# A change to a kernel

A Trainium2 kernel in Tile for eight cores. Each change is traced through the code before it is run; then its result is given, and at the end why.

## The inputs

From the reference program:

~~~python
kernel_name = 'mk_adj_ffn_d1_adj_r2_c0cf47'
_drawn_inputs = setup_float32
def setup_float32(seed: int=0):
    np.random.seed(seed)
    _w = jnp.asarray
    def _rec_inputs():
        import jax
        import jax.numpy as jnp
        _gk = jax.random.key(0)
        x = 7.22e-05 + 1 * jax.random.normal(jax.random.fold_in(_gk, 1), (64, 128, 512), jnp.float32)
        _a = jax.random.bernoulli(jax.random.fold_in(_gk, 2), 0.125, (64, 128, 128))
        _a = jnp.logical_or(_a, jnp.swapaxes(_a, -1, -2))
        _a = jnp.logical_or(_a, jnp.eye(128, dtype=bool))
        _af = _a.astype(jnp.float32)
        _af = _af * jax.random.uniform(jax.random.fold_in(_gk, 3), (64, 128, 128), jnp.float32, 0.05, 4.42607)
        adj = _af
        return (x, adj)
    x, adj = _rec_inputs()
    def _L0_gnn_setup():
        import jax, jax.numpy as jnp
        import numpy as np
        NUM_HEADS = 16
        key = jax.random.key(0)
        ks = jax.random.split(key, 7)
        B, N, D = (16, 256, 512)
        return {'x': jax.random.normal(ks[0], (B, N, D), dtype=jnp.float32), 'spatial_encoding': jax.random.normal(ks[1], (B, N, N), dtype=jnp.float32), 'edge_encoding': jax.random.normal(ks[2], (B, N, N), dtype=jnp.float32), 'Wq': jax.random.normal(ks[3], (D, D), dtype=jnp.float32) * D ** (-0.5), 'Wk': jax.random.normal(ks[4], (D, D), dtype=jnp.float32) * D ** (-0.5), 'Wv': jax.random.normal(ks[5], (D, D), dtype=jnp.float32) * D ** (-0.5), 'Wo': jax.random.normal(ks[6], (D, D), dtype=jnp.float32) * D ** (-0.5)}
    _L0_gnn_all = _L0_gnn_setup()
    _L0_gnn_in = {k: v for k, v in _L0_gnn_all.items() if k in ('Wq', 'Wk', 'Wv', 'Wo')}
    del _L0_gnn_all
    def _L0_ffn_setup():
        import jax, jax.numpy as jnp
        import numpy as np
        B, S, D, E, K = (4, 1024, 512, 8, 2)
        EPS, W_THRES, TEMP = (0.0001, 0.1, 1.0)
        key = jax.random.key(0)
        k1, k2, k3, k4, k5 = jax.random.split(key, 5)
        x = jax.random.normal(k1, (B, S, D), dtype=jnp.float32)
        gate_W = jax.random.normal(k2, (D, E), dtype=jnp.float32) * 0.02
        gate_b = jnp.zeros((E,), dtype=jnp.float32)
        expert_W = jax.random.normal(k3, (E, D, D), dtype=jnp.float32) * 0.02
        expert_b = jnp.zeros((E, D), dtype=jnp.float32)
        return {'x': x, 'gate_W': gate_W, 'gate_b': gate_b, 'expert_W': expert_W, 'expert_b': expert_b}
    _L0_ffn_all = _L0_ffn_setup()
    _L0_ffn_in = {k: v for k, v in _L0_ffn_all.items() if k in ('gate_W', 'gate_b', 'expert_W', 'expert_b')}
    del _L0_ffn_all
    return {'x': x, 'adj': adj, 'L0_gnn_Wq': _L0_gnn_in['Wq'], 'L0_gnn_Wk': _L0_gnn_in['Wk'], 'L0_gnn_Wv': _L0_gnn_in['Wv'], 'L0_gnn_Wo': _L0_gnn_in['Wo'], 'L0_ffn_gate_W': _L0_ffn_in['gate_W'], 'L0_ffn_gate_b': _L0_ffn_in['gate_b'], 'L0_ffn_expert_W': _L0_ffn_in['expert_W'], 'L0_ffn_expert_b': _L0_ffn_in['expert_b']}
def setup_float32(seed=0):
    import zlib
    import numpy as np
    out = dict(_drawn_inputs(seed))
    spreads = {'L0_ffn_gate_b': (0.0, 0.1), 'L0_ffn_expert_b': (0.0, 0.1)}
    factors = {}
    for name, (base, spread) in spreads.items():
        noise = np.random.default_rng([zlib.crc32(name.encode()), seed]).standard_normal(out[name].shape)
        drawn = base * np.exp(spread * noise) if base else spread * noise
        out[name] = jnp.asarray(drawn.astype(out[name].dtype))
    for name, factor in factors.items():
        out[name] = (out[name] * factor).astype(out[name].dtype)
    return out
def setup_inputs():
    return {k: jnp.asarray(v).astype(jnp.bfloat16) for k, v in setup_float32(0).items()}
~~~

## The kernel

This version passes the check below.

~~~python
import numpy as np
import ml_dtypes
from concourse import mybir
import concourse.bass as bass
from concourse.libnrt import (
    PhysicalAddress,
    get_dma_mask_from_physical,
    logical_to_physical_core_id,
)
BF = mybir.dt.bfloat16
F32 = mybir.dt.float32
U32 = mybir.dt.uint32
ALU = mybir.AluOpType
ACT = mybir.ActivationFunctionType
AX = mybir.AxisListType
ENG = mybir.EngineType
NB = 8
GROUPS = ()
CAP = 4
I32 = mybir.dt.int32
EPS = 1e-4
WTH = 0.1
def input_shard_spec():
    m = ("core_a", "core_b", "hbm")
    return {"x": (m, None, None), "adj": (m, None, None)}
def kernel(tc, ins, outs):
    nc = tc.nc
    out = outs[0]
    x, adj = ins["x"], ins["adj"]
    pid_sp = nc.sync.partition_id()
    is0 = pid_sp == 0
    bf = ml_dtypes.bfloat16
    ident_np = np.eye(128, dtype=np.float32).astype(bf)
    sel_np = np.zeros((128, 4, 128), np.float32)
    for i in range(4):
        for g in range(4):
            sel_np[32 * i + g, g, :] = 1.0
    blk_np = np.zeros((128, 32), np.float32)
    for p in range(128):
        blk_np[p, p % 32] = 2.0
    const_np = np.concatenate(
        [ident_np, blk_np.astype(bf), sel_np.reshape(128, 512).astype(bf)], axis=1
    )
    const_d = nc.inline_tensor(const_np)
    tri_np = np.concatenate(
        [np.triu(np.ones((128, 128), np.float32), 1), np.ones((128, 128), np.float32)], axis=1
    ).astype(bf)
    tri_d = nc.inline_tensor(tri_np)
    NTM = 2 * CAP + 7
    tl = np.arange(NTM, dtype=np.float32)
    row = np.concatenate([
        np.tile(128.0 * np.arange(CAP), 8),
        np.repeat(tl, 8),
        128.0 * CAP * np.arange(8),
        tl,
    ]).astype(np.float32)
    cf_d = nc.inline_tensor(np.tile(row, (128, 1)))
    NCF = row.shape[0]
    with (
        tc.tile_pool(name="cst", bufs=1) as cst,
        tc.tile_pool(name="sb", bufs=2) as sb,
        tc.tile_pool(name="small", bufs=2) as sm,
        tc.tile_pool(name="psS", bufs=1, space=bass.MemoryType.PSUM) as psS,
        tc.tile_pool(name="psM", bufs=1, space=bass.MemoryType.PSUM) as psM,
        tc.tile_pool(name="psF", bufs=1, space=bass.MemoryType.PSUM) as psF,
        tc.tile_pool(name="psT", bufs=1, space=bass.MemoryType.PSUM) as psT,
        tc.tile_pool(name="psO", bufs=1, space=bass.MemoryType.PSUM) as psO,
    ):
        const = cst.tile([128, 672], BF, name="const")
        xs = [cst.tile([128, 2, 512], BF, name=f"xs{p}") for p in range(4)]
        adjs = cst.tile([128, NB, 128], BF, name="adjs")
        adjR = [cst.tile([128, 4, 4, 128], BF, name=f"adjR{h}") for h in range(2)]
        adjT = [None] * NB
        wraw = [cst.tile([128, 4, 512], BF, name=f"wraw{i}") for i in range(3)]
        wraw.append(wraw[0])
        wT = [cst.tile([128, 4, 512], BF, name=f"wT{i}") for i in range(4)]
        ew = cst.tile([128, 4, 8 * 512], BF, name="ew")
        tri = cst.tile([128, 256], BF, name="tri")
        cf = cst.tile([128, NCF], F32, name="cf")
        zero = cst.tile([128, 512], BF, name="zero")
        recv = nc.dram_tensor("recv", [NB, 7, 128, 512], BF)
        class Group:
            pass
        groups = []
        for gi, (s0, ns) in enumerate(GROUPS):
            G = Group()
            G.i, G.s0, G.ns, G.nt = gi, s0, ns, 2 * ns + 7
            G.xd = nc.dram_tensor(f"xd{gi}", [8 * CAP * 128, 512], BF)
            G.yd = nc.dram_tensor(f"yd{gi}", [G.nt * 128, 512], BF)
            G.cum = [cst.tile([128, 8], BF, name=f"cum{gi}_{i}") for i in range(ns)]
            G.ohk = cst.tile([128, ns, 2, 8], F32, name=f"ohk{gi}")
            G.posk = cst.tile([128, ns, 2], F32, name=f"posk{gi}")
            G.wk = cst.tile([128, ns, 2], F32, name=f"wk{gi}")
            G.xb = [cst.tile([128, 512], F32, name=f"xb{gi}_{i}") for i in range(ns)]
            G.scat = []
            groups.append(G)
        eb = cst.tile([8, 512], BF, name="eb")
        gw = cst.tile([128, 4, 8], BF, name="gw")
        gb = cst.tile([1, 8], BF, name="gb")
        ones1 = cst.tile([1, 128], BF, name="ones1")
        xnT = [cst.tile([128, 4, 256], BF, name=f"xnT{p}") for p in range(2)] * 2
        QT = [cst.tile([128, 4, 256], BF, name=f"QT{p}") for p in range(3)]
        KT = [cst.tile([128, 4, 256], BF, name=f"KT{p}") for p in range(3)]
        QT.append(QT[0])
        KT.append(KT[0])
        V = [cst.tile([128, 16, 33], BF, name=f"V{b}") for b in range(NB)]
        negm = [cst.tile([128, 4, 32], BF, name=f"negm{i}") for i in range(2)]
        iota8 = cst.tile([128, 8], F32, name="iota8")
        nhalf = cst.tile([128, 2], F32, name="nhalf")
        tph = psT.tile([128, 2, 512], BF, name="tph")
        ob = psO.tile([128, 512], F32, name="ob")
        tn = [0]
        def tp_tile():
            tn[0] += 1
            return tph[:, tn[0] % 2, :]
        ident = const[:, 0:128]
        blk = const[:, 128:160].unsqueeze(1).to_broadcast([128, 4, 32])
        sel = const[:, 160:672].rearrange("p (g m) -> p g m", g=4)
        W = [ins["L0_gnn_Wq"], ins["L0_gnn_Wk"], ins["L0_gnn_Wv"], ins["L0_gnn_Wo"]]
        xr = x.rearrange("(p b) n d -> p n b d", b=2)
        def wload(eng, i):
            eng.dma_start(wraw[i][:], W[i].rearrange("(c p) d -> p c d", p=128))
        nc.gpsimd.memset(zero[:], 0.0)
        nc.sync.dma_start(xs[0][:], xr[0])
        nc.scalar.dma_start(const[:], const_d[:, :])
        wload(nc.sync, 0)
        wload(nc.scalar, 1)
        nc.sync.dma_start(xs[1][:], xr[1])
        nc.sync.dma_start(adjs[:], adj.rearrange("b n m -> n b m"))
        wload(nc.sync, 2)
        nc.sync.dma_start(xs[2][:], xr[2])
        nc.sync.dma_start(xs[3][:], xr[3])
        nc.sync.dma_start(tri[:], tri_d[:, :])
        nc.sync.dma_start(cf[:], cf_d[:, :])
        nc.sync.dma_start(gw[:], ins["L0_ffn_gate_W"].rearrange("(c p) e -> p c e", p=128))
        nc.sync.dma_start(gb[:], ins["L0_ffn_gate_b"].rearrange("(o e) -> o e", o=1))
        nc.sync.dma_start(eb[:], ins["L0_ffn_expert_b"][:, :])
        for e in range(8):
            nc.sync.dma_start(
                ew[:, :, e * 512:(e + 1) * 512],
                ins["L0_ffn_expert_W"][e].rearrange("(c p) f -> p c f", p=128),
            )
        for G in groups:
            for h in range(2):
                nc.sync.dma_start(
                    G.xd[h * 16 * 128:(h + 1) * 16 * 128, :]
                    .rearrange("(c p) d -> p c d", p=128),
                    zero[:].unsqueeze(1).to_broadcast([128, 16, 512]),
                )
        nc.gpsimd.memset(nhalf[:], -0.5)
        for t in negm:
            nc.vector.memset(t[:], 0.0)
        for b in range(NB):
            nc.gpsimd.memset(V[b][:, :, 32:33], 1.0)
        nc.gpsimd.memset(ones1[:], 1.0)
        nc.gpsimd.iota(iota8[:], pattern=[[1, 8]], base=0, channel_multiplier=0,
                       allow_small_or_imprecise_dtypes=True)
        with tc.collective(
            replica_groups=[list(range(8))], shared_outs=[recv[:, :, :, :]], sems=NB
        ) as cc:
            def ln_stats(srcs, tag):
                n = len(srcs)
                mv = sm.tile([128, n, 2], F32, name="mv", tag="mv" + tag)
                rs = sm.tile([128, n], F32, name="rs", tag="rs" + tag)
                for q, src in enumerate(srcs):
                    st = sm.tile([128, 6], F32, name="bnst", tag="bnst" + tag)
                    nc.vector.bn_stats(st[:], src)
                    nc.vector.bn_aggr(mv[:, q, :], st[:])
                nc.gpsimd.tensor_scalar(rs[:], mv[:, :, 1], 1e-5, None, op0=ALU.add)
                nc.gpsimd.tensor_tensor(rs[:], rs[:], nhalf[:, 0:n], op=ALU.pow)
                return mv, rs
            def ln_apply(dst, src, mv, rs, q):
                nc.vector.tensor_scalar(
                    dst, src, mv[:, q, 0:1], rs[:, q:q + 1],
                    op0=ALU.subtract, op1=ALU.mult,
                )
            def transpose4(dst, src, eng=None):
                ps = tp_tile().rearrange("p (k n) -> p k n", k=4)
                for k in range(4):
                    nc.tensor.transpose(ps[:, k, :], src[:, k * 128:(k + 1) * 128], ident)
                nc.scalar.copy(dst, ps)
            wn = [0]
            def wtrans(i):
                for hf in range(2):
                    ps = psS.tile([128, 2, 512], BF, name="wtp", tag=f"S{wn[0] % 4}")
                    for kk in range(2):
                        kd = 2 * hf + kk
                        for c in range(4):
                            nc.tensor.transpose(
                                ps[:, kk, c * 128:(c + 1) * 128],
                                wraw[i][:, c, kd * 128:(kd + 1) * 128], ident,
                            )
                    if wn[0] % 2:
                        nc.vector.tensor_copy(wT[i][:, 2 * hf:2 * hf + 2, :], ps[:])
                    else:
                        nc.scalar.copy(wT[i][:, 2 * hf:2 * hf + 2, :], ps[:])
                    wn[0] += 1
            def ln1(p):
                mv, rs = ln_stats([xs[p][:, q, :] for q in range(2)], "a")
                xns = []
                for q in range(2):
                    xn = sb.tile([128, 512], BF, name="xn", tag="xn")
                    ln_apply(xn[:], xs[p][:, q, :], mv, rs, q)
                    xns.append(xn)
                return [
                    (lambda q=q: transpose4(xnT[p][:, :, q * 128:(q + 1) * 128], xns[q]))
                    for q in range(2)
                ]
            def mm_tile(tag=None):
                if tag is None:
                    return psM.tile([128, 512], F32, name="mm", tag="mm")
                if tag == "ff":
                    return psF.tile([128, 512], F32, name="ff", tag="ff")
                return psS.tile([128, 512], F32, name="mms", tag=tag)
            def proj_qk(p, i, oo, tag="ff", dve=False):
                ps = mm_tile(tag)
                for q in range(2):
                    o = 2 * oo + q
                    for k in range(4):
                        nc.tensor.matmul(
                            ps[:, q * 256:(q + 1) * 256],
                            wT[i][:, k, o * 128:(o + 1) * 128],
                            xnT[p][:, k, :], start=(k == 0), stop=(k == 3),
                        )
                d = (QT, KT)[i][p][:, 2 * oo:2 * oo + 2, :]
                pr = ps[:].rearrange("p (q t) -> p q t", q=2)
                if dve:
                    nc.vector.tensor_scalar(
                        d, pr, 512.0 ** -0.5 if i == 0 else 1.0, None, op0=ALU.mult)
                else:
                    nc.scalar.activation(
                        d, pr, ACT.Copy, scale=512.0 ** -0.5 if i == 0 else 1.0)
            def proj_v(b, tag="ff"):
                ps = mm_tile(tag)
                p, q = divmod(b, 2)
                for k in range(4):
                    nc.tensor.matmul(
                        ps[:], xnT[p][:, k, q * 128:(q + 1) * 128], wT[2][:, k, :],
                        start=(k == 0), stop=(k == 3),
                    )
                nc.scalar.copy(V[b][:, :, 0:32], ps[:].rearrange("p (h d) -> p h d", h=16))
            def proj(p):
                r = []
                for i in range(2):
                    for oo in range(2):
                        r.append(lambda i=i, oo=oo: proj_qk(p, i, oo))
                for q in range(2):
                    r.append(lambda q=q: proj_v(2 * p + q))
                return r
            def adj_t(b, tag="ff"):
                ps = mm_tile(tag)
                for j in range(4):
                    for i in range(4):
                        nc.tensor.matmul(
                            ps[32 * i:32 * i + 32, j * 128:(j + 1) * 128],
                            adjs[:, b, 32 * j:32 * j + 32], ident,
                            start=True, stop=True, tile_position=(0, 32 * i),
                            skip_group_check=True,
                        )
                adjT[b] = sb.tile([128, 4, 128], BF, name="adjT", tag="adjT", bufs=4)
                nc.scalar.copy(adjT[b][:].rearrange("p j n -> p (j n)"), ps[:])
            def adj_r(hf, j, tag="ff"):
                ps = mm_tile(tag)
                for i in range(4):
                    nc.tensor.matmul(
                        ps[32 * i:32 * i + 32, :], ident[:, 32 * j:32 * j + 32],
                        adjs[:, 4 * hf:4 * hf + 4, :].rearrange("p b m -> p (b m)"),
                        start=True, stop=True, tile_position=(0, 32 * i),
                        skip_group_check=True,
                    )
                nc.scalar.copy(adjR[hf][:, j].rearrange("p b m -> p (b m)"), ps[:])
            def score_mm(T, b, bias, lh, rh, nmT=None):
                p, q = divmod(b, 2)
                ts = slice(q * 128, (q + 1) * 128)
                for j in range(4):
                    for i in range(4):
                        r = slice(32 * i, 32 * i + 32)
                        nc.tensor.matmul(
                            T[i][:, :, 32 * j:32 * j + 32], bias[r, j, :], blk[r],
                            start=(j == 0), stop=True, tile_position=(32 * i, 0),
                            skip_group_check=(j > 0),
                        )
                for g in range(4):
                    for i in range(4):
                        r = slice(32 * i, 32 * i + 32)
                        nc.tensor.matmul(
                            T[i][:, g, :], lh[p][r, g, ts], rh[p][r, g, ts],
                            start=False, stop=True, tile_position=(32 * i, 0),
                            skip_group_check=True,
                        )
                if nmT is not None:
                    for g in range(4):
                        for i in range(4):
                            r = slice(32 * i, 32 * i + 32)
                            nc.tensor.matmul(
                                T[i][:, g, :], sel[r, g, :], nmT[r, :],
                                start=False, stop=True, tile_position=(32 * i, 0),
                                skip_group_check=True,
                            )
            def score_tiles(name):
                return [psS.tile([128, 4, 128], F32, name=f"{name}{i}", tag=f"S{i}")
                        for i in range(4)]
            def scores(b):
                S = score_tiles("S")
                score_mm(S, b, adjT[b], QT, KT)
                for i in range(4):
                    nc.vector.tensor_reduce(
                        negm[b % 2][:, i, 0:4], S[i][:], axis=AX.X, op=ALU.max, negate=True
                    )
            def max_t(b):
                ps = tp_tile()[:, 0:128]
                nc.tensor.transpose(
                    ps, negm[b % 2][:].rearrange("p a c -> p (a c)"), ident)
                nmT = sb.tile([128, 128], BF, name="nmT", tag="nmT")
                nc.scalar.copy(nmT[:], ps)
                return nmT
            def scores_t(b, nmT):
                ST = score_tiles("ST")
                score_mm(ST, b, adjR[b // 4][:, :, b % 4, :], KT, QT, nmT)
                PT = []
                for i in range(4):
                    t = sb.tile([128, 4, 128], BF, name="PT", tag=f"PT{i}")
                    nc.scalar.activation(t[:], ST[i][:], ACT.Exp)
                    PT.append(t)
                return PT
            def pv(b, PT, hf, oN):
                nm = negm[b % 2]
                o = (ob if hf == 0 else mm_tile())[:, 0:264].rearrange("p (i g d) -> p i g d", i=2, g=4)
                for ii in range(2):
                    for g in range(4):
                        h = 4 * g + 2 * hf + ii
                        nc.tensor.matmul(
                            o[:, ii, g, :], PT[2 * hf + ii][:, g, :], V[b][:, h, :],
                            start=True, stop=True,
                        )
                rr = sm.tile([128, 2, 4], F32, name="rr", tag="rr")
                mk = sm.tile([128, 2, 4], F32, name="mk", tag="mk")
                nc.vector.reciprocal(rr[:], o[:, :, :, 32])
                nc.vector.scalar_tensor_tensor(
                    mk[:], o[:, :, :, 32], 128.0, nm[:, 2 * hf:2 * hf + 2, 0:4],
                    op0=ALU.not_equal, op1=ALU.logical_or,
                )
                nc.vector.tensor_tensor(rr[:], rr[:], mk[:], op=ALU.mult)
                nc.vector.tensor_tensor(
                    oN[:, :, 2 * hf:2 * hf + 2, :].rearrange("p g i d -> p i g d"),
                    o[:, :, :, 0:32],
                    rr[:].unsqueeze(3).to_broadcast([128, 2, 4, 32]), op=ALU.mult,
                )
            def out_proj(b, oT):
                ps = mm_tile()
                for k in range(4):
                    nc.tensor.matmul(ps[:], oT[:, k, :], wT[3][:, k, :],
                                     start=(k == 0), stop=(k == 3))
                x2 = sb.tile([128, 512], BF, name="x2", tag="x2")
                nc.vector.tensor_tensor(x2[:], ps[:], xs[b // 2][:, b % 2, :], op=ALU.add)
                mv, rs = ln_stats([x2[:]], "b")
                x2n = sb.tile([128, 512], BF, name="x2n", tag="x2n")
                ln_apply(x2n[:], x2[:], mv, rs, 0)
                return x2, x2n
            def gate_mm(x2T):
                gp = ob[:, 264:272]
                nc.tensor.matmul(gp, ones1[:], gb[:], start=True, stop=False)
                for k in range(4):
                    nc.tensor.matmul(gp, x2T[:, k, :], gw[:, k, :],
                                     start=False, stop=(k == 3))
                return gp
            def gate(gp):
                s = sm.tile([128, 8], F32, name="s", tag="s")
                nc.vector.tensor_scalar(s[:], gp, EPS, None, op0=ALU.max)
                t8 = sm.tile([128, 8], F32, name="t8", tag="t8")
                i8 = sm.tile([128, 8], U32, name="i8", tag="i8")
                nc.vector.max(t8[:], s[:])
                d8 = sm.tile([128, 8], F32, name="d8", tag="d8")
                nc.vector.tensor_scalar(d8[:], t8[:], t8[:, 0:1], None, op0=ALU.subtract)
                e8 = sm.tile([128, 8], F32, name="e8", tag="e8")
                es = sm.tile([128, 1], F32, name="es", tag="es")
                nc.scalar.activation(e8[:], d8[:], ACT.Exp, accum_out=es[:])
                nc.vector.max_index(i8[:], t8[:], s[:])
                oh = sm.tile([128, 2, 8], F32, name="oh", tag="oh")
                nc.vector.tensor_tensor(
                    oh[:], iota8[:].unsqueeze(1).to_broadcast([128, 2, 8]),
                    i8[:, 0:2].unsqueeze(2).to_broadcast([128, 2, 8]), op=ALU.is_equal)
                ri = sm.tile([128, 1], F32, name="ri", tag="ri")
                nc.vector.reciprocal(ri[:], es[:])
                w2 = sm.tile([128, 2], F32, name="w2", tag="w2")
                wt = sm.tile([128, 1], F32, name="wt", tag="wt")
                nc.vector.tensor_scalar(w2[:], e8[:, 0:2], ri[:], WTH, op0=ALU.mult, op1=ALU.max)
                nc.vector.scalar_tensor_tensor(
                    wt[:], w2[:, 0:1], w2[:, 1:2], w2[:, 0:1], op0=ALU.add, op1=ALU.bypass)
                rt = sm.tile([128, 1], F32, name="rt", tag="rt")
                nc.vector.reciprocal(rt[:], wt[:])
                nc.vector.tensor_scalar(w2[:], w2[:], rt[:], 0.5, op0=ALU.mult, op1=ALU.mult)
                c1 = sm.tile([128, 8], F32, name="c1", tag="c1")
                cb = sm.tile([128, 8], BF, name="cb", tag="cb")
                nc.vector.tensor_scalar(c1[:], oh[:, 0, :], w2[:, 0:1], None, op0=ALU.mult)
                nc.vector.scalar_tensor_tensor(
                    cb[:], oh[:, 1, :], w2[:, 1:2], c1[:], op0=ALU.mult, op1=ALU.add)
                return cb, oh, w2
            def comb_t(cb):
                ct = tp_tile()[0:8, 0:128]
                nc.tensor.transpose(ct, cb[:], ident)
                cT = sb.tile([8, 128], BF, name="cT", tag="cT")
                nc.scalar.copy(cT[:], ct)
                return cT
            thr = cf[:, 0:8 * CAP].rearrange("p (e t) -> p e t", e=8)
            tcon = cf[:, 8 * CAP:8 * CAP + 8 * NTM].rearrange("p (t e) -> p t e", e=8)
            reg0 = cf[:, 8 * CAP + 8 * NTM:8 * CAP + 8 * NTM + 8]
            tlin = cf[:, 8 * CAP + 8 * NTM + 8:NCF]
            def route(G, bb, oh, w2, x2n, x2, cT):
                b = bb - G.s0
                ohs = sm.tile([128, 8], BF, name="ohs", tag="ohs")
                nc.vector.tensor_tensor(ohs[:], oh[:, 0, :], oh[:, 1, :], op=ALU.add)
                nc.gpsimd.tensor_copy(G.ohk[:, b], oh[:])
                nc.gpsimd.tensor_copy(G.wk[:, b], w2[:])
                pp = ob[:, 272:280]
                nc.tensor.matmul(pp, tri[:, 0:128], ohs[:], start=True, stop=(b == 0))
                if b > 0:
                    nc.tensor.matmul(pp, tri[:, 128:256], G.cum[b - 1][:], start=False, stop=True)
                    nc.gpsimd.tensor_tensor(G.cum[b][:], G.cum[b - 1][:], ohs[:], op=ALU.add)
                else:
                    nc.gpsimd.tensor_copy(G.cum[b][:], ohs[:])
                pf = sm.tile([128, 8], F32, name="pf", tag="pf")
                nc.vector.tensor_tensor(pf[:], pp, reg0, op=ALU.add)
                pm = sm.tile([128, 2, 8], F32, name="pm", tag="pm")
                nc.vector.tensor_tensor(
                    pm[:], oh[:], pf[:].unsqueeze(1).to_broadcast([128, 2, 8]), op=ALU.mult)
                nc.vector.tensor_reduce(G.posk[:, b, :], pm[:], axis=AX.X, op=ALU.add)
                ix = sm.tile([128, 2], U32, name="ix", tag="ix")
                nc.vector.tensor_copy(ix[:], G.posk[:, b, :])
                for j in range(2):
                    i = nc.gpsimd.indirect_dma_start(
                        out=G.xd[:, :],
                        out_offset=bass.IndirectOffsetOnAxis(ap=ix[:, j:j + 1], axis=0),
                        in_=x2n[:], in_offset=None,
                    )
                    for q in G.scat:
                        tc.declare_no_dep(i.ins, q.ins, reason="distinct rows")
                    G.scat.append(i)
                ps = mm_tile()
                nc.tensor.matmul(ps[:], cT[:], eb[:], start=True, stop=True)
                nc.vector.tensor_tensor(G.xb[b][:], ps[:], x2[:], op=ALU.add)
            def tile_map(G):
                tot = ob[:, 280:288]
                nc.tensor.matmul(tot, tri[:, 128:256], G.cum[G.ns - 1][:], start=True, stop=True)
                tt = cst.tile([128, 8], F32, name=f"tt{G.i}")
                nc.vector.tensor_copy(tt[:], tot)
                c1 = cst.tile([128, 8, CAP], F32, name=f"mc1{G.i}")
                nc.vector.tensor_tensor(
                    c1[:], tt[:].unsqueeze(2).to_broadcast([128, 8, CAP]), thr, op=ALU.is_gt)
                nt = cst.tile([128, 8], F32, name=f"nt{G.i}")
                nc.vector.tensor_reduce(nt[:], c1[:], axis=AX.X, op=ALU.add)
                one8 = cst.tile([128, 8], F32, name=f"one8{G.i}")
                nc.vector.memset(one8[:], 1.0)
                end = cst.tile([128, 8], F32, name=f"end{G.i}")
                nc.vector.tensor_tensor_scan(end[:], one8[:], nt[:], 0.0,
                                             op0=ALU.mult, op1=ALU.add)
                le = cst.tile([128, G.nt, 8], F32, name=f"le{G.i}")
                nc.vector.tensor_tensor(
                    le[:], end[:].unsqueeze(1).to_broadcast([128, G.nt, 8]), tcon[:, 0:G.nt], op=ALU.is_le)
                et = cst.tile([128, G.nt], F32, name=f"et{G.i}")
                nc.vector.tensor_reduce(et[:], le[:], axis=AX.X, op=ALU.add)
                nc.vector.tensor_tensor(
                    le[:], le[:], nt[:].unsqueeze(1).to_broadcast([128, G.nt, 8]), op=ALU.mult)
                bt = cst.tile([128, G.nt], F32, name=f"bt{G.i}")
                nc.vector.tensor_reduce(bt[:], le[:], axis=AX.X, op=ALU.add)
                nc.vector.tensor_scalar(et[:], et[:], 7.0, None, op0=ALU.min)
                eo = cst.tile([128, G.nt], I32, name=f"eo{G.i}")
                nc.vector.tensor_scalar(eo[:], et[:], 512.0, None, op0=ALU.mult)
                rw = cst.tile([128, G.nt], F32, name=f"rw{G.i}")
                nc.vector.tensor_tensor(rw[:], tlin[:, 0:G.nt], bt[:], op=ALU.subtract)
                nc.vector.scalar_tensor_tensor(
                    rw[:], et[:], float(CAP), rw[:], op0=ALU.mult, op1=ALU.add)
                ro = cst.tile([128, G.nt], I32, name=f"ro{G.i}")
                nc.vector.tensor_scalar(ro[:], rw[:], 8.0 * CAP - 1, 128.0,
                                        op0=ALU.min, op1=ALU.mult)
                sh = cst.tile([128, 8], F32, name=f"sh{G.i}")
                nc.vector.tensor_tensor(sh[:], end[:], nt[:], op=ALU.subtract)
                nc.vector.scalar_tensor_tensor(
                    sh[:], sh[:], 128.0, reg0, op0=ALU.mult, op1=ALU.subtract)
                pm = cst.tile([128, G.ns * 2, 8], F32, name=f"pmk{G.i}")
                nc.vector.tensor_tensor(
                    pm[:], G.ohk[:].rearrange("p b j e -> p (b j) e"),
                    sh[:].unsqueeze(1).to_broadcast([128, G.ns * 2, 8]), op=ALU.mult)
                yp = cst.tile([128, G.ns * 2], F32, name=f"yp{G.i}")
                nc.vector.tensor_reduce(yp[:], pm[:], axis=AX.X, op=ALU.add)
                yi = cst.tile([128, G.ns * 2], U32, name=f"yi{G.i}")
                nc.vector.tensor_tensor(
                    yi[:], yp[:], G.posk[:].rearrange("p b j -> p (b j)"), op=ALU.add)
                return eo, ro, yi
            def tile_loads(G, ro):
                xg = []
                for t in range(G.nt):
                    r = nc.sync.value_load(ro[0:1, t:t + 1], min_val=0,
                                           max_val=(8 * CAP - 1) * 128)
                    g = sb.tile([128, 512], BF, name="xg", tag="xg", bufs=15)
                    d = nc.sync.dma_start(g[:], G.xd[bass.ds(r, 128), :])
                    for q in G.scat:
                        tc.add_manual_dep(
                            d.ins, q.ins.name,
                            mybir.DependencyInfo(mybir.DependencyClass.Sync,
                                                 mybir.DependencyReason.DATA),
                            reason="rows placed")
                    xg.append(g)
                return xg
            def tile_pieces(G, eo, xg):
                xgT = {}
                def tr(t):
                    xgT[t] = sb.tile([128, 4, 128], BF, name="xgT", tag="xgT", bufs=3)
                    transpose4(xgT[t][:], xg[t])
                def mm(t):
                    ev = nc.tensor.value_load(eo[0:1, t:t + 1], min_val=0, max_val=7 * 512)
                    if t % 2:
                        ps = psF.tile([128, 512], F32, name="ff", tag="ff")
                    else:
                        ps = mm_tile()
                    for k in range(4):
                        nc.tensor.matmul(ps[:], xgT[t][:, k, :], ew[:, k, bass.ds(ev, 512)],
                                         start=(k == 0), stop=(k == 3))
                    y = sb.tile([128, 512], BF, name="y", tag="y", bufs=4)
                    if t % 2:
                        nc.scalar.copy(y[:], ps[:])
                    else:
                        nc.vector.tensor_copy(y[:], ps[:])
                    nc.sync.dma_start(G.yd[t * 128:(t + 1) * 128, :], y[:])
                r = [lambda: tr(0)]
                for t in range(G.nt):
                    if t + 1 < G.nt:
                        r.append(lambda t=t: (tr(t + 1), mm(t)))
                    else:
                        r.append(lambda t=t: mm(t))
                return r
            def collect(G, bb, yi):
                b = bb - G.s0
                g = []
                for j in range(2):
                    t = sb.tile([128, 512], BF, name="yg", tag=f"yg{j}", bufs=3)
                    nc.gpsimd.indirect_dma_start(
                        out=t[:], out_offset=None, in_=G.yd[:, :],
                        in_offset=bass.IndirectOffsetOnAxis(
                            ap=yi[:, 2 * b + j:2 * b + j + 1], axis=0),
                    )
                    g.append(t)
                nc.vector.scalar_tensor_tensor(
                    G.xb[b][:], g[0][:], G.wk[:, b, 0:1], G.xb[b][:], op0=ALU.mult, op1=ALU.add)
                ot = sb.tile([128, 512], BF, name="ot", tag="ot", bufs=4)
                nc.vector.scalar_tensor_tensor(
                    ot[:], g[1][:], G.wk[:, b, 1:2], G.xb[b][:], op0=ALU.mult, op1=ALU.add)
                nc.sync.dma_start(out[bb], ot[:])
                send(bb, ot)
            def comb_scale(cb, x2T):
                xe = []
                for hf in range(2):
                    ps = mm_tile()
                    for q in range(4):
                        e = 4 * hf + q
                        nc.tensor.matmul(
                            ps[:, q * 128:(q + 1) * 128],
                            cb[:, e:e + 1].to_broadcast([128, 128]), ident,
                            start=True, stop=True)
                    cB = sb.tile([128, 4, 128], BF, name="cB", tag="cB")
                    nc.scalar.copy(cB[:].rearrange("p e n -> p (e n)"), ps[:])
                    t = sb.tile([128, 4, 4, 128], BF, name="xe", tag=f"xe{hf}")
                    nc.vector.tensor_tensor(
                        t[:], x2T[:].unsqueeze(1).to_broadcast([128, 4, 4, 128]),
                        cB[:].unsqueeze(2).to_broadcast([128, 4, 4, 128]), op=ALU.mult)
                    xe.append(t)
                return xe
            def ffn(b, x2, cT, xe):
                st = {}
                def piece(e):
                    if e == 0:
                        st["ps"] = psF.tile([128, 512], F32, name="ff", tag="ff")
                        nc.tensor.matmul(st["ps"][:], cT[:], eb[:], start=True, stop=False)
                    ps = st["ps"]
                    for k in range(4):
                        nc.tensor.matmul(
                            ps[:], xe[e // 4][:, e % 4, k, :], ew[:, k, e * 512:(e + 1) * 512],
                            start=False, stop=(e == 7 and k == 3))
                    if e == 7:
                        ot = sb.tile([128, 512], BF, name="ot", tag="ot", bufs=4)
                        nc.vector.tensor_tensor(ot[:], ps[:], x2[:], op=ALU.add)
                        nc.sync.dma_start(out[b], ot[:])
                        send(b, ot)
                return [lambda e=e: piece(e) for e in range(8)]
            def rank0_store(b):
                nc.sync.dma_start(
                    out.rearrange("(r b) n d -> b r n d", r=8)[b, 1:8],
                    recv[b], cond=is0, cond_hint=True,
                )
            def send(b, ot):
                for arm in tc.SwitchCoreId([ENG.Pool], n=256):
                    r = arm.logical % 8
                    base = arm.logical - r
                    node = arm.node_id_4 & 1
                    dst = logical_to_physical_core_id(base, node, trn_type="TRN2")
                    if r == 0:
                        if b > 0:
                            if b == 1:
                                cc.wait_entry_barrier(synchronizes=[recv[:, :, :, :]])
                            tot = 0
                            for q in range(1, 8):
                                src = logical_to_physical_core_id(
                                    base + q, node, trn_type="TRN2")
                                tot += bin(get_dma_mask_from_physical(src, dst)).count("1")
                            cc.wait_inc(cc.sems[b - 1], tot, acquire=[recv[b - 1]])
                    elif b < NB:
                        me = arm.pa.phys
                        pa = PhysicalAddress.from_phys(dst)
                        cc.remote_dma(
                            recv[b, r - 1], ot[:], remote_sem=cc.sems[b],
                            pid=pa.pnc, routing_id=pa.rid,
                            dma_engine_mask=get_dma_mask_from_physical(me, dst),
                        )
                if b > 0:
                    rank0_store(b - 1)
            fill = []
            pre = []
            turn = [0]
            def keep_warm():
                ps = mm_tile("ff")
                for k in range(2):
                    i = nc.tensor.matmul(ps[:], ident, wT[0][:, k, :], start=True, stop=True)
                    tc.keep_in_program_order(i)
            def filler(n):
                for _ in range(n):
                    turn[0] += 1
                    if pre:
                        pre.pop(0)[1]()
                    elif fill:
                        fill.pop(0)()
                    else:
                        keep_warm()
            def need(b):
                while pre and pre[0][0] <= b:
                    pre.pop(0)[1]()
            def add_pre(p, tr):
                e = [lambda: adj_t(2 * p), tr[0], tr[1]] + proj(p)
                e.append(lambda: adj_t(2 * p + 1))
                if p == 0 or p == 2:
                    e += [lambda j=j: adj_r(p // 2, j) for j in range(4)]
                pre.extend((2 * p, f) for f in e)
            tr = ln1(0)
            wtrans(0)
            for f in tr:
                f()
            tr1 = ln1(1)
            proj_qk(0, 0, 0, "S2")
            proj_qk(0, 0, 1, "S3", dve=True)
            wtrans(1)
            proj_qk(0, 1, 0, "S0")
            proj_qk(0, 1, 1, "S1", dve=True)
            adj_t(0, "S2")
            pre += [(1, lambda j=j: adj_r(0, j)) for j in range(4)]
            pre.append((1, lambda: adj_t(1)))
            wload(nc.sync, 3)
            wtrans(2)
            proj_v(0, "S0")
            proj_v(1, "S1")
            add_pre(1, tr1)
            prev = None
            maps = []
            def gate_stage(prev, x2T):
                gp = gate_mm(x2T)
                return gate(gp)
            def finish_gate(prev, x2T, g):
                cb, oh, w2 = g
                b = prev[0]
                cT = comb_t(cb)
                G = next((q for q in groups if q.s0 <= b < q.s0 + q.ns), None)
                if G is not None:
                    route(G, b, oh, w2, prev[2], prev[1], cT)
                    if b == G.s0 + G.ns - 1:
                        eo, ro, yi = tile_map(G)
                        xg = tile_loads(G, ro)
                        fill.extend(tile_pieces(G, eo, xg))
                        fill.extend((lambda q=q: collect(G, q, yi))
                                    for q in range(G.s0, G.s0 + G.ns))
                else:
                    xe = comb_scale(cb, x2T)
                    fill.extend(ffn(b, prev[1], cT, xe))
            scores(0)
            filler(6)
            nmT = max_t(0)
            need(1)
            for b in range(NB):
                PT = scores_t(b, nmT)
                if prev is not None:
                    x2T = sb.tile([128, 4, 128], BF, name="x2T", tag="x2T")
                    transpose4(x2T[:], prev[2])
                filler(2)
                oN = sb.tile([128, 4, 4, 32], BF, name="oN", tag="oN")
                pv(b, PT, 0, oN)
                pv(b, PT, 1, oN)
                if b + 1 < NB:
                    need(b + 1)
                    scores(b + 1)
                if prev is not None:
                    g = gate_stage(prev, x2T)
                filler(2)
                oT = sb.tile([128, 4, 128], BF, name="oT", tag="oT")
                transpose4(oT[:], oN[:].rearrange("p g i d -> p (g i d)"))
                if b == 0:
                    wtrans(3)
                filler(1)
                x2, x2n = out_proj(b, oT)
                filler(2)
                if b + 1 < NB:
                    nmT = max_t(b + 1)
                if prev is not None:
                    finish_gate(prev, x2T, g)
                if b in (0, 2):
                    p = b // 2 + 2
                    tr = ln1(p)
                    add_pre(p, tr)
                filler(2)
                prev = (b, x2, x2n)
            x2T = sb.tile([128, 4, 128], BF, name="x2T", tag="x2T")
            transpose4(x2T[:], prev[2])
            g = gate_stage(prev, x2T)
            finish_gate(prev, x2T, g)
            filler(len(fill))
            send(NB, None)
~~~

## The check

Each version is built for the chip and then run in the instruction-level simulator with its race detector on. The run must end, and the outputs must be finite and agree with the reference within bounds. A version can fail by a data race, a semaphore race, a deadlock, NaN or inf, wrong values, a read of memory that it has not written, or a refusal by the build. The simulator fills memory that was never written with NaN and refuses most reads of bytes that still belong to an earlier tile. Tile gives a tile its slot at its first write; tiles of one tag take their slots in the order in which the code first writes them, while other ready work may be reordered; a deadlock over slots is found when the kernel is built.

## Change 1, to the kernel above

~~~diff
--- before.py
+++ after.py
@@ -616,20 +616,13 @@
             fill = []
             pre = []
             turn = [0]
-            def keep_warm():
-                ps = mm_tile("ff")
-                for k in range(2):
-                    i = nc.tensor.matmul(ps[:], ident, wT[0][:, k, :], start=True, stop=True)
-                    tc.keep_in_program_order(i)
             def filler(n):
                 for _ in range(n):
                     turn[0] += 1
-                    if pre:
+                    if pre and (turn[0] % 2 or not fill):
                         pre.pop(0)[1]()
                     elif fill:
                         fill.pop(0)()
-                    else:
-                        keep_warm()
             def need(b):
                 while pre and pre[0][0] <= b:
                     pre.pop(0)[1]()
@@ -678,45 +671,57 @@
                 else:
                     xe = comb_scale(cb, x2T)
                     fill.extend(ffn(b, prev[1], cT, xe))
-            scores(0)
-            filler(6)
-            nmT = max_t(0)
-            need(1)
-            for b in range(NB):
-                PT = scores_t(b, nmT)
-                if prev is not None:
-                    x2T = sb.tile([128, 4, 128], BF, name="x2T", tag="x2T")
-                    transpose4(x2T[:], prev[2])
+            def slots():
+                base = [1, 1, 2, 1, 2, 2]
+                extra = (len(pre) + 1) // 2
+                for q in range(extra):
+                    base[(2, 4, 5, 0, 1, 3)[q % 6]] += 1
+                return base
+            with tc.manual_schedule(engines={ENG.PE}):
+                scores(0)
+                filler(6)
+                nmT = max_t(0)
+                need(1)
+                for b in range(NB):
+                    sl = slots()
+                    PT = scores_t(b, nmT)
+                    if prev is not None:
+                        x2T = sb.tile([128, 4, 128], BF, name="x2T", tag="x2T")
+                        transpose4(x2T[:], prev[2])
+                    filler(sl[0])
+                    oN = sb.tile([128, 4, 4, 32], BF, name="oN", tag="oN")
+                    pv(b, PT, 0, oN)
+                    if prev is not None:
+                        g = gate_stage(prev, x2T)
+                    filler(sl[1])
+                    pv(b, PT, 1, oN)
+                    if b + 1 < NB:
+                        need(b + 1)
+                        scores(b + 1)
+                    filler(sl[2])
+                    oT = sb.tile([128, 4, 128], BF, name="oT", tag="oT")
+                    transpose4(oT[:], oN[:].rearrange("p g i d -> p (g i d)"))
+                    if prev is not None:
+                        finish_gate(prev, x2T, g)
+                    if b == 0:
+                        wtrans(3)
+                    filler(sl[3])
+                    x2, x2n = out_proj(b, oT)
+                    if b in (0, 2):
+                        p = b // 2 + 2
+                        tr = ln1(p)
+                        add_pre(p, tr)
+                    filler(sl[4])
+                    if b + 1 < NB:
+                        nmT = max_t(b + 1)
+                    filler(sl[5])
+                    prev = (b, x2, x2n)
+                x2T = sb.tile([128, 4, 128], BF, name="x2T", tag="x2T")
                 filler(2)
-                oN = sb.tile([128, 4, 4, 32], BF, name="oN", tag="oN")
-                pv(b, PT, 0, oN)
-                pv(b, PT, 1, oN)
-                if b + 1 < NB:
-                    need(b + 1)
-                    scores(b + 1)
-                if prev is not None:
-                    g = gate_stage(prev, x2T)
-                filler(2)
-                oT = sb.tile([128, 4, 128], BF, name="oT", tag="oT")
-                transpose4(oT[:], oN[:].rearrange("p g i d -> p (g i d)"))
-                if b == 0:
-                    wtrans(3)
+                transpose4(x2T[:], prev[2])
                 filler(1)
-                x2, x2n = out_proj(b, oT)
-                filler(2)
-                if b + 1 < NB:
-                    nmT = max_t(b + 1)
-                if prev is not None:
-                    finish_gate(prev, x2T, g)
-                if b in (0, 2):
-                    p = b // 2 + 2
-                    tr = ln1(p)
-                    add_pre(p, tr)
-                filler(2)
-                prev = (b, x2, x2n)
-            x2T = sb.tile([128, 4, 128], BF, name="x2T", tag="x2T")
-            transpose4(x2T[:], prev[2])
-            g = gate_stage(prev, x2T)
-            finish_gate(prev, x2T, g)
-            filler(len(fill))
+                g = gate_stage(prev, x2T)
+                filler(4)
+                finish_gate(prev, x2T, g)
+                filler(len(fill))
             send(NB, None)
~~~

### Trace

1. Hunks in order.
 - Hunk 1 deletes `keep_warm`, which used tag "ff" in psF.
 - Hunk 1 also changes `filler`: `if pre and (turn[0] % 2 or not fill)` now alternates `pre` and `fill`, and nothing is emitted when both are empty. This touches the order of "ff" tiles (psF, `bufs=1`).
 - Hunk 2 adds `slots()`, pure Python over `len(pre)`.
 - Hunk 2 wraps the main loop in `tc.manual_schedule(engines={ENG.PE})`.
 - Inside the loop, `gate_stage` moves between the two `pv` calls (bank of `ob`), `finish_gate` moves before `out_proj`, `max_t` moves after `add_pre`, and filler counts become `sl[...]`.
 - The tail gets `filler(2)`, `filler(1)`, `filler(4)` around the last block's stages.

2. `keep_warm` removal. Its matmuls wrote "ff" tiles that nothing read. No semaphore or later reader goes with it. In `filler`, the missing else branch just emits nothing. This part closes.

3. `gate_stage` between `pv(b, PT, 0, oN)` and `pv(b, PT, 1, oN)`. `pv` with hf 0 writes `ob[:, 0:264]` with `start=True, stop=True` per matmul, while hf 1 uses `mm_tile()`, a psM bank. `gate_mm` writes `ob[:, 264:272]` with `start=True` on its first matmul only.
 The Trainium skill's PSUM page says a first_mm clears written bits over the whole 2 KiB bank, not data. Does that hurt an open group? Each pv matmul is a complete group, so no partial sum is waiting in columns 0 to 263. The gate's five matmuls are emitted together, with no other ob matmul between them. The data that `pv` left stays readable for `reciprocal(rr[:], o[:, :, :, 32])`. Values survive the move.

4. `finish_gate` before `out_proj`. It uses `g` from the same trip, `prev` from the previous one, and `x2T`, written at the top of the trip. `prev` is replaced only at the bottom, so names are defined before use. `comb_scale` takes psM "mm" tiles with complete use per half (matmuls, then the scalar copy), and `out_proj` takes the next one. No "mm" tile is left open across another.

5. What the PE order now is. Inside `manual_schedule(engines={ENG.PE})` the PE stream is held to the order in which the code emits it; the implementation is not printed, but the name and argument leave little else. Earlier, ready PE work could be moved ahead of a matmul waiting for a slot. The question becomes whether any PSUM tile is left open while a later tile of the same single-slot tag is first written. The candidates are "ff" (`bufs=1`), "mm" (`bufs=1`) and S0 to S3.

6. Users of "ff". `proj_qk`, `proj_v`, `adj_t` and `adj_r` all default to `tag="ff"`, and each completes within one call. `ffn` is different: piece 0 does `st["ps"] = psF.tile([128, 512], F32, name="ff", tag="ff")`, and pieces 1 to 7 keep accumulating in it. Piece 7 carries `stop=(e == 7 and k == 3)` and the vector add that reads it. The tile is therefore open from piece 0 to piece 7, eight separate `fill` entries. Can a `pre` entry fall between them?

7. Run the queues. Before the loop, `pre` holds 4 `adj_r` and `adj_t(1)`, then `add_pre(1)` adds adj_t(2), two transposes, six projections and adj_t(3), 10 entries. The total is 15.
 `filler(6)`: `fill` is empty, so `not fill` is true and six entries go (turn 6), leaving 9. `need(1)` meets key 2 and pops nothing.

8. Trip b=0. `extra = (9 + 1) // 2 = 5` raises indices 2, 4, 5, 0, 1, so `sl = [2, 2, 3, 1, 3, 3]`. `fill` is empty throughout.
 sl[0] leaves 7 (turn 8), sl[1] leaves 5 (10), sl[2] leaves 2 (13), sl[3] leaves 1 (14).
 `add_pre(2)` adds adj_t(4), two transposes, six projections, adj_t(5) and four `adj_r(1, j)`: 14, giving 15.
 sl[4] leaves 12 (17), sl[5] leaves 9 (20). What remains is two proj_qk, two proj_v, adj_t(5) and adj_r(1,0..3).

9. Trip b=1. `extra` is 5 again, so `sl` is the same.
 sl[0] pops two proj_qk (turn 22). sl[1] pops two proj_v (24). `need(2)` pops nothing, since the keys are 4. sl[2] pops adj_t(5), adj_r(1,0), adj_r(1,1) (27). `pre` keeps adj_r(1,2) and adj_r(1,3).
 Now `finish_gate` for block 0 runs; `GROUPS = ()`, so G is None and `fill.extend(ffn(...))` adds eight pieces.
 sl[3]=1: turn 28 is even and `fill` is not empty, so the `pre` branch is false and ffn piece 0 runs, opening "ff" tile A.
 `out_proj(1)` follows. sl[4]=3: turn 29 is odd and `pre` has entries, so `adj_r(1, 2)` runs and its first matmul needs "ff" tile B.

10. Is there a slot for B? psF has `bufs=1`. Tile A's release depends on all its accessors, including the matmuls of pieces 1 to 7 and the vector add of piece 7. Piece 1 comes at turn 30, after `adj_r(1, 2)` in the PE order. So adj_r's matmul waits for A's release, and A's release waits for matmuls queued behind it on the same engine. That is a cycle.
 Could the scheduler lift pieces 1 to 7 over it, as in the earlier version? Not with PE under manual order. Nor could B go first, since A's first write precedes it in code.

11. Other places, briefly. `adjT` has `bufs=4`: adj_t(4) reuses block 0's slot after `scores(0)`, and adj_t(5) reuses block 1's after `scores(1)`, so both readers are emitted earlier. The S tags: `wtrans(3)` comes after `scores(1)`, whose readers are vector reduces; no PE reader of those tiles remains. The tail's last `finish_gate` may queue a second ffn behind the first, but `fill` is in order, so those tiles do not interleave.

12. Weighing. The moved gate, the dropped warm-up and the adjT slots hold. The alternating filler puts a one-slot "ff" tile inside an open ffn accumulation at turn 29, with PE order fixed. This does not depend on timing and should be found at build as a slot deadlock. The remaining doubt is only what `manual_schedule` enforces. The forecast is a deadlock.

Verdict before the run: it deadlocks (chance of passing: 5 in 100).

### Result

The version deadlocked.

~~~text
concourse.bass_interp.DeadlockException: Deadlock detected!
Tile ff_1082 (needed by I-1083, InstMatmult from kernel.py::265) is waiting for a slot of tag 'ff' (without tag= or offset=, a tile's tag is its name) of pool 'psF' (bufs=1); all of that tag's slots are held by ff_1060.
If the tiles on a line above must be live at the same time, raise bufs= for their tag or give some of them another tag.
Core 0, ins I-1084, InstMatmult from kernel.py::265 deadlocked waiting for instruction I-1083, InstMatmult from kernel.py::265 to start in instruction I-1084
Core 0, ins I-1085, InstMatmult from kernel.py::265 deadlocked waiting for instruction I-1084, InstMatmult from kernel.py::265 to start in instruction I-1085
Core 0, ins I-1087, InstTensorCopy from kernel.py::271 deadlocked waiting for instruction I-1083, InstMatmult from kernel.py::265 to complete in instruction I-1087
Core 0, ins I-1087, InstTensorCopy from kernel.py::271 deadlocked waiting for instruction I-1085, InstMatmult from kernel.py::265 to complete in instruction I-1087
Core 0, ins I-1087, InstTensorCopy from kernel.py::271 deadlocked waiting for instruction I-1086, InstMatmult 
~~~

## Trying a fix

Steps 9 and 10 found this: `ff_1060` fits the accumulator opened by `ffn` piece 0, and `ff_1082` the `adj_r(1, 2)` tile, whose matmuls begin at I-1083. The repair tried here keeps `pre` out of an open `ffn`; the printed PSUM tiles already take all eight banks.

~~~diff
--- before.py
+++ after.py
@@ -620,5 +620,5 @@
                 for _ in range(n):
                     turn[0] += 1
-                    if pre and (turn[0] % 2 or not fill):
+                    if pre and len(fill) % 8 == 0 and (turn[0] % 2 or not fill):
                         pre.pop(0)[1]()
                     elif fill:
@@ -626,4 +626,6 @@
             def need(b):
                 while pre and pre[0][0] <= b:
+                    while len(fill) % 8:
+                        fill.pop(0)()
                     pre.pop(0)[1]()
             def add_pre(p, tr):
~~~

With `GROUPS` empty, `fill` grows by eights, so a nonzero remainder marks an open accumulator; both queues now respect it. The new risk is backlog: `x2` and `xe` have two slots. Recounted, each `ffn(b)` ends before `out_proj(b + 2)` and `finish_gate` for block b + 2, the last `pre` entry goes in `need(6)`, and the tail drains. What remains is a hidden wait under fixed PE order. Chance of passing: 86 in 100.

The patched version passed the check.

The run confirms that the slot cycle is gone under fixed PE order; the patched version was not run on a chip. The patch cures the fault. By recount it gives up most of hunk 1's alternation: `ffn` starts on even turns 28, 52 and 64 while `pre` waits, so no `pre` entry runs while `fill` has pieces. The drain added to `need` never fires in these counts, so the run does not test it.

## Why change 1 failed

The rule is in the message: a new tile of a tag waits while all of that tag's slots are held. That manual order forbids lifting pieces 1 to 7 is inferred from its name and these results.

The passing kernel also opens `ffn` (pieces 0 and 1, trip b=2) before `add_pre(3)` queues `adj_t(6)` on "ff". What protected it there was that PE had no manual order, so the later pieces could go first.

On a chip. The build stops while the instructions are being ordered, so no program exists and nothing reaches a chip.

The trace in hindsight. Steps 9 and 10 decided it, and they hold. The recount agrees: 15 entries, 9 after `filler(6)`, `sl = [2, 2, 3, 1, 3, 3]`, 15 after `add_pre(2)`, 9 entering b=1, two left at `finish_gate`. The first message confirms the tag and its single slot; which `adj_r` call waits comes from the count. Steps 5 and 10 rested on a guess about `manual_schedule`, whose code is not printed; the deadlock supports it, and so does the pass of the kernel before, which has a like overlap on "ff" without that order. The pass of the patched version does not test it, since no other "ff" tile is first written there while an `ffn` is open.

To carry over. When a change fixes one engine's order and interleaves two work queues, check every one-slot tag whose tile stays open across several queue entries. Run the turns by hand to see whether the other queue first writes that tag before the last entry that uses the open tile.
